# A change to a kernel

A Trainium2 kernel in raw Bass. Each change is traced through the code before it is run; then its result is given, and at the end why.

## The inputs

The reference program's inputs, by name, type and shape:

~~~text
L0_attn_x: float32 [2, 1024, 512]
L0_attn_Wq: float32 [512, 512]
L0_attn_bq: float32 [512]
L0_attn_Wk: float32 [128, 512]
L0_attn_bk: float32 [128]
L0_attn_Wv: float32 [128, 512]
L0_attn_bv: float32 [128]
L0_attn_Wo: float32 [512, 512]
L0_attn_bo: float32 [512]
L0_ffn_gate_w: float32 [1408, 512]
L0_ffn_up_w: float32 [1408, 512]
L0_ffn_down_w: float32 [512, 1408]
L0_ffn_gate_s: float32 [1408]
L0_ffn_up_s: float32 [1408]
L0_ffn_down_s: float32 [512]
~~~

## The kernel

This version passes the check below. Parts that the changes do not touch are left out, as marked.

~~~python
import itertools
from contextlib import ExitStack
import numpy as np
import concourse.bass as bass
import concourse.mybir as mybir
F32 = mybir.dt.float32
F32R = mybir.dt.float32r
BF16 = mybir.dt.bfloat16
ALU = mybir.AluOpType
ACT = mybir.ActivationFunctionType
AX = mybir.AxisListType
B, T, D = 2, 1024, 512
NKV, HD, F = 8, 16, 1408
KT = D // 128
FI = F // 128
NG = B * NKV
LEAD = 4
NP_ = 9
QPART = (0, 1, 0)
KPART = (0, 0, 1)
KEPT = 6
NC_ = 16 * len(KPART)
class Count:
    def __init__(self, sem):
        self.sem, self.v, self.after = sem, 0, {}
    def next(self, key=None, n=1):
        self.v += n
        self.after[key] = self.v
        return self.sem, n
    def at(self, key=None):
        return self.sem, self.after.get(key, 1)
class Once:
    def __init__(self, e):
        self.e, self.passed = e, {}
    def wait_ge(self, sem, value):
        if value > self.passed.get(sem, 0):
            self.passed[sem] = value
            self.e.wait_ge(sem, value)
class Blank:
    def __getattr__(self, name):
        return lambda *a, **k: self
    def __enter__(self):
        return self
    def __exit__(self, *a):
        return False
    def __lt__(self, other):
        return True
def post_ln_layer(nc, xT_d, x_d, wqk_d, wv_d, bqk_d, bv_d, wo_d, bo_d, wf_d, gs_d, us_d, ds_d,
                  cos_d, sin_d, id_d, sel_d, out_d):
    mscr = nc.dram_tensor("mscr", [2, 2, 4, 512], F32, kind="Internal").ap()
    pscr = nc.dram_tensor("pscr", [2 * 5, 2, 128, 1024], F32, kind="Internal").ap()
    vscr = nc.dram_tensor("vscr", [8, 256, 1024], F32, kind="Internal").ap()
    tscr = nc.dram_tensor("tscr", [3, 512, 512], F32, kind="Internal").ap()
    rscr = nc.dram_tensor("rscr", [8, 8, 1024], F32, kind="Internal").ap()
    with ExitStack() as ctx:
        def sb(name, shape, dt=F32):
            return ctx.enter_context(nc.sbuf_tensor(name, shape, dt))
# ... lines 58 to 71 left out
        ve = sb("ve", [128, 2, 4])
        nmx = sb("nmx", [128, 2, 32])
        msp = sb("msp", [128, 32], F32R)
        mrow = sb("mrow", [128, 2, 32])
# ... lines 76 to 81 left out
        A = sb("A", [128, 17152])
# ... lines 83 to 92 left out
        NB_ = 9216 + 512 * (NP_ - 1) + 2208 + 1024 + 6144 + 1024
# ... lines 94 to 96 left out
        def at(name, off, shape, dt=F32):
            return nc.alloc_sbuf_tensor_at(name, shape, dt, offset=base + off)
        sel = at("sel", base_a - base + 4 * 14720, [128, 6, 128], F32R)
        hi_r = [at(f"hi_r{i}", base_a - base + 4 * (11264 + 1024 * i), [128, 1024], F32R) for i in range(2)]
        lo_r = [at(f"lo_r{i}", base_a - base + 4 * (9216 + 1024 * i), [128, 1024], F32R) for i in range(2)]
        in_a = lambda c: base_a - base + 4 * c
        xl = at("xl", in_a(3072), [128, 2, KT, 512], F32R)
        xh = [at(f"xh{j}", in_a(13824 + 512 * j) if j < 6 else 86656 + 2048 * (j - 6), [128, 512], F32R)
              for j in range(8)]
        wl = [at(f"wl{m}", in_a(512 * m), [128, KT, 128], F32R) for m in range(5)]
        wh = [at(f"wh{m}", p, [128, KT, 128], F32R)
              for m, p in enumerate((84608, in_a(2048), in_a(0), in_a(512), 82560))]
        xh0 = [at(f"xh0{j}", 66176 + 2048 * j, [128, 512], F32R) for j in range(8)]
        xl0 = [at(f"xl0{j}", base_x - base + 2048 * j, [128, 512], F32R) for j in range(8)]
        wh0 = {m: at(f"wh0{m}", 82560 + 4096 * (m - 1), [128, KT, 128], F32R) for m in (1, 2, 3)}
        wl0 = {m: at(f"wl0{m}", 84608 + 4096 * (m - 1), [128, KT, 128], F32R) for m in (1, 2, 3)}
        ath = [at(f"ath{k}", in_a(3072 + 1024 * k), [128, 1024], F32R) for k in range(KT)]
        atl = [at(f"atl{k}", 66176 + 4096 * k, [128, 1024], F32R) for k in range(KT)]
        woh = at("woh", in_a(13824), [128, KT, 512], F32R)
        wol = at("wol", base_wo - base, [128, KT, 512], F32R)
        o = 0
        Qt, Kt = [], []
        for i in range(3):
            Qt.append(at(f"Qt{i}", 4 * o, [128, 2, 1024], F32R))
            Kt.append(at(f"Kt{i}", 4 * o + 8192, [128, 1024], F32R))
            o += 3072
        Pb = [Bn[:, o + 512 * i:o + 512 * i + 512] for i in range(NP_ - 1)] + [P8[:, :]]
        o += 512 * (NP_ - 1)
        Vflat = Bn[:, o:o + 2208]
        Vp = Bn[:, o:o + 2176].rearrange("p (b t v c) -> p b t v c", b=B, t=8, v=NKV)
        vo = o
        o += 2208
        pvs = [Bn[:, o + 512 * i:o + 512 * i + 512] for i in range(2)]
        o += 1024
        AT = [Bn[:, o + 1024 * i:o + 1024 * i + 1024] for i in range(6)]
        o += 6144
        RB = Bn[:, o:o + 1024]
        o += 1024
        assert o == NB_
        PSA = ctx.enter_context(nc.psum_tensor("PSA", [128, 4, 512], F32))
        PS2 = ctx.enter_context(nc.psum_tensor("PS2", [128, 3, 512], F32))
        PV = ctx.enter_context(nc.psum_tensor("PV", [128, 512], F32))
        sg = [at("sg0", 8192, [128, 512])[:, :], at("sg1", 28672, [128, 512])[:, :]]
        hTx = [[at(f"hT{p}{i}", 2048 * (2 * i + j), [128, 512], F32R) for j, p in enumerate("hl")] for i in range(2)]
        x1Tx = [[at(f"x1T{p}{n}", o + 8192 * j, [128, KT, 512], F32R) for j, p in enumerate("hl")]
                for n, o in enumerate((12288, 32 * ((base_a + 8223) // 32) - base))]
        hTz = [[at(f"hz{p}{i}", (12288 + 4096 * i if i < 4 else in_a(12800 + 1024 * (i - 4))) + 2048 * j, [128, 512], F32R)
                for j, p in enumerate("hl")] for i in range(KEPT)]
        wplace = ([32768, 34816, 10240] + [53248, 55296, 30720] + [74368, 76416, 78464] + [80512, 94848]
                  + [36864 + 2048 * j for j in range(8)] + [57344 + 2048 * j for j in range(4)]
                  + [in_a(7680 + 512 * j) for j in range(10)])
        wr = [[at(f"wr{i}_{j}", wplace[3 * i + j], [128, 512], F32R) for j in range(3)] for i in range(FI)]
        ath1 = [at(f"ath1{k}", in_a(12800 + 1024 * k), [128, 1024], F32R) for k in range(KT)]
        atl1 = [at(f"atl1{k}", 66176 + 4096 * ((4 + k) % 6), [128, 1024], F32R) for k in range(KT)]
        woh1 = [at(f"woh1{k}", p, [128, 512], F32R)
                for k, p in enumerate((in_a(6160), in_a(6672), 90752, 92800))]
        yt = [at(f"yt{j}", 12288 + 4096 * j, [128, 1024])[:, :] for j in range(2)]
        x1Tf = [at("x1Tf0", 10240, [128, KT, 512]), at("x1Tf1", 36864, [128, KT, 512])]
        hTf = [at(f"hTf{i}", 30720 + 2048 * i, [128, 512])[:, :] for i in range(3)]
        zzf = at("zzf", 30720 + 14336, [128, 4, 512])
        lowsum, lowf = at("lowsum", 80512, [128, 512])[:, :], at("lowf", 78464, [128, 512])[:, :]
        x1 = [x1a[:, :, :], x1b[:, :, :]]
        def zz(x, t):
            return A[:, 512 * t:512 * t + 512] if x else zzf[:, t, :]
        def pair_of(tile, j):
            return tile[:, 2 * j:2 * j + 2, :].rearrange("p j c -> p (j c)")
        def bank(i):
            return PS2[:, i, :] if i < 3 else PV[:, :]
        def cols_of(i, h):
            return [t[:, 512 * h:512 * h + 512] for t in (qraw[i], qrots[i], cosT, sinT)]
        def h_parts(q):
            return hTx[q % 2] if q < 4 * FI - KEPT else hTz[q - 4 * FI + KEPT]
        counts = []
        def count(name):
            counts.append(Count(ctx.enter_context(nc.semaphore(name))))
            return counts[-1]
        def counts_of(name, keys):
            return {k: count(f"{name}{k}") for k in keys}
        landed = counts_of("l_", (
            [f"xT{h}{k}" for h in range(2) for k in range(KT)] + [f"wq{m}" for m in range(5)]
            + ["bqk", "sel", "sin0", "cos0", "sin1", "cos1", "wv", "bv", "id", "wo", "bo", "ds", "gs", "us"]
            + [f"x{b}{part}" for b in range(B) for part in range(4)] + ["xTb0", "xTb1"]
            + [f"wf{i}" for i in range(FI)] + ["wo2", "wo3"]))
        parts_out = counts_of("parts_out", range(2))
        swapped_in = counts_of("swapped_in", range(2))
        rows_in = counts_of("rows_in", range(3))
        max_in = counts_of("max_in", range(3))
        max_out = counts_of("max_out", range(2))
        num_out = counts_of("num_out", range(2))
        num_in = counts_of("num_in", range(2))
        den_in, rec_out, rec_in = count("den_in"), count("rec_out"), count("rec_in")
        x1_out = counts_of("x1_out", range(1, 4))
        x1_in = counts_of("x1_in", range(1, 4))
        out_out = counts_of("out_out", range(2))
        wr_in = {(i, p): count(f"wr_in{i}_{p}") for i in range(FI) for p in range(2)}
        pe_first, pe_pick = count("pe_first"), count("pe_pick")
        pe_proj, pe_val, pe_max = count("pe_proj"), count("pe_val"), count("pe_max")
        pe_score, pe_pv, pe_out = count("pe_score"), count("pe_pv"), count("pe_out")
        pe_flag, pe_turn, pe_gate, pe_down = count("pe_flag"), count("pe_turn"), count("pe_gate"), count("pe_down")
        act_ev, act_hi, act_pick = count("act_ev"), count("act_hi"), count("act_pick")
        act_split, act_exp, act_pv = count("act_split"), count("act_exp"), count("act_pv")
        act_silu, act_h, act_x, act_parts = count("act_silu"), count("act_h"), count("act_x"), count("act_parts")
        dve_const, dve_rope, dve_lo, dve_pick = count("dve_const"), count("dve_rope"), count("dve_lo"), count("dve_pick")
        dve_val, dve_ms, dve_rec = count("dve_val"), count("dve_ms"), count("dve_rec")
        dve_max = counts_of("dve_max", range(3))
        dve_y, dve_st, dve_x1, dve_flag = count("dve_y"), count("dve_st"), count("dve_x1"), count("dve_flag")
        dve_gate, dve_h, dve_x, dve_z = count("dve_gate"), count("dve_h"), count("dve_x"), count("dve_z")
        dve_out, dve_turn, dve_parts = count("dve_out"), count("dve_turn"), count("dve_parts")
        pool_ms = count("pool_ms")
        pool_one, pool_cs, pool_rope = count("pool_one"), count("pool_cs"), count("pool_rope")
        pool_split, pool_xb, pool_at = count("pool_split"), count("pool_xb"), count("pool_at")
        pool_low, pool_ve, pool_add = count("pool_low"), count("pool_ve"), count("pool_add")
        U = 16 * NG
        SPLIT = U - 12
        HELD = 4 * FI - KEPT
        stream = [(n, qt, g) for n in range(NG) for qh in range(2) for qt in range(4 * qh, 4 * qh + 4)
                  for g in (2, 0, 3, 1)]
        jobs = [(0, 1), (0, 2), (0, 3), (1, 4), (1, 0), (1, 1), (1, 2), (1, 3)]
        project_at = {(1, 10): 2, (4, 10): 3, (5, 2): 4, (6, 2): 5, (8, 2): 6, (8, 10): 7}
        rope_end = {(0, 2): (0, "h0"), (0, 4): (0, "h1"), (0, 5): (0, "out"),
                    (0, 6): (1, "rope"), (0, 10): (1, "h0"), (0, 12): (1, "h1"), (0, 13): (1, "out")}
        for at_u, j in project_at.items():
            u0 = 16 * at_u[0] + at_u[1] + 8
            rope_end.update({divmod(u0, 16): (j, "h0"), divmod(u0 + 2, 16): (j, "h1"), divmod(u0 + 3, 16): (j, "out")})
        values_at = (2, 10)
        out_at = {(10, 2): 0, (10, 10): 1, (11, 2): 2, (11, 10): 3}
        norm_at = {(10, 10): 0, (11, 2): 1, (11, 10): 2}
        recip_at = {(2, 13): 0, (4, 13): 1, (6, 5): 2, (8, 5): 3, (10, 5): 4, (12, 5): 5, (14, 5): 6}
        divide_at = {divmod(16 * n + v + 6, 16): kc for (n, v), kc in recip_at.items()}
        gather_at = {(n, {0: 13}.get(n, 5)): n + 2 for n in range(NG - 2)}
        x_at = {(part // 2, 8 * (part % 2)): (0, part) for part in range(4)}
        x_at.update({(2 + part // 2, 5 + 8 * (part % 2)): (1, part) for part in range(4)})
        ffn_at, low_at = {}, {}
        for i in range(FI):
            ffn_at.setdefault(divmod((181, 184, 189, 192, 204, 205, 207, 209, 221, 223, 228)[i], 16), []).append(i)
            low_at.setdefault(divmod(180 + 8 * (1, 1, 2, 3, 4, 4, 5, 5, 6, 6, 7)[i], 16), []).append(i)
        before_flag = 508
        crosswise = (0, 2, 1, 3)
        def p_index(c):
            return c % NP_ if c < 4 * SPLIT else (c + 4) % (NP_ - 1)
        p_user, p_before = {}, {}
        for c in range(4 * U):
            p_before[c] = p_user.get(p_index(c))
            p_user[p_index(c)] = c
        def slot_of(k):
            return k % 3 if k <= 20 else (k + (k >= before_flag)) % 2
        def by_halves(k):
            return k >= 24
        def last_steps(hh):
            return sorted({slot_of(k): k for k in range(16 * hh, 16 * hh + 16)}.values())
        def joined(hh):
            return hh >= 1
        def apart(hh):
            return 1 <= hh < 2 * NG - 1
        def low_max(hh):
            return (pool_ms if apart(hh) else dve_ms).at(("low", hh))
        def whole(hh):
            if joined(hh):
                return [dve_ms.at(("join", hh))]
            return [dve_max[slot_of(k)].at(k) for k in last_steps(hh)]
        def slot_pair(s):
            return PSA[:, 2 * s:2 * s + 2, :] if s < 2 else PS2[:, 0:2, :]
        score_bank = {}
        for c in range(4 * SPLIT):
            score_bank[c] = len(score_bank) % 3
        oldest = len(score_bank)
        last_ring = [oldest % 3, (oldest + 1) % 3, (oldest + 2) % 3, 4, 5]
        for i, (u, g) in enumerate(itertools.product(range(SPLIT, U), crosswise)):
            score_bank[4 * u + g] = last_ring[i % 5]
        def score_tile(i):
            return PS2[:, i, :] if i < 3 else PSA[:, i - 4, :]
        def free_banks(u):
            last = score_bank[4 * u + 1]
            return (last + 1) % 3, last
        def ffn_slots(x):
            if x:
                order = [("turn", 0), ("turn", 1), 0, 1, *range(3, FI + 6), ("out", 0), ("out", 1), FI + 6,
                         ("out", 2), ("out", 3), *range(FI + 7, 4 * FI)]
            else:
                order = [("turn", 0), ("turn", 1)]
                for q in range(4 * FI):
                    tb, i = divmod(q, FI)
                    order += [q, *([("out", 2 * q - 6), ("out", 2 * q - 5)] if q in (3, 4) else ())]
                    order += [("turn", 2 * tb + 2 + (i == 6))] if i in (4, 6) and tb < 3 else []
            slots = {what: (513 + j) % 2 for j, what in enumerate(order)}
            if x:
                slots["turn", 1] = slots["turn", 0]
            return slots
        def stays(x):
            return HELD if x else 4 * FI - 2
        def gate_pairs(x, tb, i, j, k):
            if x:
                return [(wr[i][j][:, 128 * k:128 * k + 128], t[:, k, :]) for t in x1Tx[tb % 2]]
            return [(wf[:, i, j, 128 * k:128 * k + 128], x1Tf[tb % 2][:, k, :])]
        def gate_bank(x, q, j):
            if x and q == 2:
                return PS2[:, score_bank[4 * U - 3 + j], :]
            return PSA[:, 2 * ffn_slots(x)[q] + j, :]
        def fill_series():
            return {u: 2 for u in range(U - 8, U)}
        def steps_done(u):
            return min(2 * LEAD + 16 + 2 * (u + 1), len(stream))
        def tensor(e):
            w = Once(e)
            bank_free, slot_free = [None] * 6, [None] * 3
            first_half_free = [None] * 3
            def clear(point):
                if point:
                    w.wait_ge(*point)
            def product(ps, b, m, h, k, first, last, done=None):
                if b == 0 and m in (0, 4):
                    w.wait_ge(*landed[f"wq{m}"].at())
                    w.wait_ge(*landed[f"xT{h}{k}"].at())
                    pairs = [(wqk[:, m, k, :], xT[:, h, k, :])]
                elif b == 0:
                    w.wait_ge(*pool_split.at(("x0", h, k)))
                    w.wait_ge(*pool_split.at(("w0", m)))
                    pairs = [(v[m][:, k, :], t[4 * h + k][:, :]) for v, t in ((wh0, xh0), (wl0, xh0), (wh0, xl0))]
                else:
                    w.wait_ge(*pool_split.at(("x", h)))
                    w.wait_ge(*pool_split.at(("w", m)))
                    hi, lo = xh[4 * h + k][:, :], xl[:, h, k, :]
                    pairs = [(wh[m][:, k, :], hi), (wl[m][:, k, :], hi), (wh[m][:, k, :], lo)]
                for i, (v, t) in enumerate(pairs):
                    end = i == len(pairs) - 1
                    op = e.matmul(ps, v, t, start=first and i == 0, stop=last and end)
                    if end and done:
                        op.then_inc(*done)
            def fill(i, h, *ks):
                for k in ks:
                    done = pe_first.next((i, h)) if k == KT - 1 else None
                    product(PSA[:, 2 * i + h, :], 0, (4, 0)[i], h, k, k == 0, k == KT - 1, done)
            def pick(i, h, m0, ps, point):
                w.wait_ge(*point)
                w.wait_ge(*act_pick.at("sel"))
                c = slice(512 * h, 512 * h + 512)
                e.matmul(ps, sel[:, m0, :], hi_r[i][:, c], start=True, stop=False)
                e.matmul(ps, sel[:, m0 + 1, :], lo_r[i][:, c], start=False, stop=True).then_inc(
                    *pe_pick.next((i, h, m0)))
            def project_half(j, h, i, ks):
                b, m = jobs[j]
                clear(bank_free[i])
                for k in ks:
                    done = pe_proj.next((b, m, h)) if k == KT - 1 else None
                    product(bank(i), b, m, h, k, k == 0, k == KT - 1, done)
                if ks[-1] == KT - 1:
                    bank_free[i] = act_ev.at((b, m, h))
            def value_rows(b, t, i, ks=range(KT)):
                h = t // 4
                w.wait_ge(*landed["wv"].at())
                if b == 0:
                    for k in range(KT):
                        w.wait_ge(*landed[f"xT{h}{k}"].at())
                else:
                    w.wait_ge(*landed[f"xTb{h}"].at())
                clear(bank_free[i])
                c = slice(128 * (t % 4), 128 * (t % 4) + 128)
                for k in ks:
                    op = e.matmul(bank(i)[:, c], xT[:, h, k, c], wv[:, k, :], start=(k == 0), stop=(k == KT - 1))
                if t % 4 == 3 and k == KT - 1:
                    op.then_inc(*pe_val.next((b, h)))
                    bank_free[i] = dve_val.at((b, h))
            def maxima_half(j):
                if j >= 2 * len(stream):
                    return
                k, h = divmod(j, 2)
                n, qt, g = stream[k]
                s = slot_of(k)
                clear(first_half_free[s] if h == 0 and first_half_free[s] else slot_free[s])
                if h == 0:
                    if n == 0:
                        for point in first_rows[qt // 4]:
                            w.wait_ge(*point)
                    else:
                        w.wait_ge(*rows_in[n % 3].at(n))
                p = 64 * (g // 2)
                op = e.matmul(slot_pair(s)[:, h, :], Qt[n % 3][p:p + NC_, g % 2, 128 * qt:128 * qt + 128],
                              Kt[n % 3][p:p + NC_, 512 * h:512 * h + 512], start=True, stop=True)
                if h == 0 and by_halves(k):
                    op.then_inc(*pe_max.next((k, 0)))
                if h == 1:
                    op.then_inc(*pe_max.next(k))
                    slot_free[s] = dve_max[s].at(k)
                    first_half_free[s] = dve_max[s].at((k, 0)) if by_halves(k) else None
            def scores(u, g):
                n, v = divmod(u, 16)
                qh, kt = divmod(v, 8)
                c = 4 * u + g
                i = score_bank[c]
                clear(bank_free[i])
                w.wait_ge(*max_in[n % 3].at(2 * n + qh))
                if n == 0:
                    for point in first_rows[qh]:
# ... lines 390 to 440 left out
            def flag_sum():
                s = before_flag % 2
                clear(slot_free[s])
                w.wait_ge(*dve_flag.at("max"))
                w.wait_ge(*dve_const.at())
                e.matmul(slot_pair(s)[0:1, 0, 0:1], lowb[:, :], ones[:, :], start=True, stop=True).then_inc(*pe_flag.next())
                slot_free[s], first_half_free[s] = dve_flag.at("flag"), None
# ... lines 448 to 508 left out
            def feed_forward(x):
                series = fill_series() if x else {}
                done = 0
                bank_free[4], bank_free[5] = first_half_free[0] or slot_free[0], slot_free[0]
                for u in range(SPLIT, U):
                    for g in crosswise:
                        scores(u, g)
                    if x and u in (SPLIT, SPLIT + 2):
                        turn_rows(x, 0, (u - SPLIT) // 2)
                    for _ in range(series.get(u, 0)):
                        gate_products(x, 0, done, done + 1)
# ... lines 520 to 533 left out
                for q in range(2 if x else 0, 4 * FI):
                    tb, i = divmod(q, FI)
                    if not x or q >= 4:
                        gate_products(x, q, 0, 16 if x else 8)
                    first_out = FI + 5 if x else 3
# ... lines 539 to 573 left out
            def advance(times):
                for _ in range(times):
                    maxima_half(next(halves))
            def pick_last(a):
                clear(bank_free[3])
                pick(1, 1, 2 + 2 * a, bank(3), pool_cs.at("lo"))
                bank_free[3] = act_pick.at(("q", 1, a))
# ... lines 581 to 600 left out
            def background(u):
# ... lines 602 to 608 left out
                if at_u in out_at:
                    t2 = out_at[at_u]
                    out_project(False, 0, t2, [bank(i) for i in pair], [bank_free[i] for i in pair])
                    for j, i in enumerate(pair):
                        bank_free[i] = dve_y.at((False, 0, 2 * t2 + j))
            for u in range(SPLIT):
                at_u = divmod(u, 16)
                for g in range(4):
# ... lines 617 to 640 left out
        def scalar(e):
            w = Once(e)
            def load(dst, src, name):
                e.dma_start(dst, src).then_inc(*landed[name].next(n=16))
            def evacuate_last():
                raw, qrot, _, _ = cols_of(1, 1)
                w.wait_ge(*pe_first.at((1, 1)))
                w.wait_ge(*landed["bqk"].at())
                e.activation(raw, PSA[:, 3, :], ACT.Identity, bias=bqk[:, 0:1]).then_inc(*act_ev.next(("first", 1, 1)))
            def swap_last():
                raw, qrot, _, _ = cols_of(1, 1)
                w.wait_ge(*act_ev.at(("first", 1, 1)))
                for p in (0, 64):
                    e.copy(qrot[64 - p:128 - p, :], raw[p:p + 64, :]).then_inc(*act_ev.next("swapped"))
            def round_first(i, h, point):
                w.wait_ge(*point)
                e.copy(hi_r[i][:, 512 * h:512 * h + 512], cols_of(i, h)[0]).then_inc(*act_hi.next(("first", i, h)))
            def place(dst, src, point, key):
                w.wait_ge(*point)
                e.copy(dst, src).then_inc(*act_pick.next(key))
            def round_w(m):
                w.wait_ge(*landed[f"wq{m}"].at())
                e.copy(wh0[m][:, :, :], wqk[:, m]).then_inc(*act_split.next(("w0", m)))
            def round_x(*js):
                for j in js:
                    h, k = divmod(j, KT)
                    w.wait_ge(*landed[f"xT{h}{k}"].at())
                    e.copy(xh0[j][:, :], xT[:, h, k, :]).then_inc(*act_split.next(("x0", h, k)))
# ... lines 669 to 679 left out
            def round_half(j, h):
                c = slice(512 * h, 512 * h + 512)
                w.wait_ge(*pool_rope.at((j, "rope")))
                e.copy(qrots[j % 2][:, c].bitcast(F32R), qraw[j % 2][:, c]).then_inc(*act_hi.next((j, h)))
            def exponent(u, g):
                c = 4 * u + g
                w.wait_ge(*pe_score.at(c))
                if p_before[c] is not None:
                    w.wait_ge(*pe_pv.at(p_before[c] // 4))
                e.activation(Pb[p_index(c)], score_tile(score_bank[c]), ACT.Exp, scale=0.25).then_inc(*act_exp.next(c))
            def finish(u):
                if u % 8 == 7:
                    h = u // 8
                    w.wait_ge(*pe_pv.at(u))
                    if h >= 2:
                        w.wait_ge(*num_out[h % 2].at(h - 2))
                    e.copy(pvs[h % 2], PV[:, :]).then_inc(*act_pv.next(h))
# ... lines 697 to 708 left out
            def free_of_attention():
                w.wait_ge(*pe_pv.at(U - 1))
                w.wait_ge(*num_out[0].at(2 * NG - 2))
                w.wait_ge(*num_out[1].at(2 * NG - 1))
# ... lines 713 to 732 left out
            def round_x1(tb, *ks):
                for k in ks:
                    w.wait_ge(*x1_in[tb].at())
                    hi, lo = x1Tx[tb % 2]
                    e.copy(hi[:, k, :], lo[:, k, :].bitcast(F32)).then_inc(*act_x.next(("x", tb, k)))
            def round_rows(k):
                w.wait_ge(*pool_at.at(4 + k))
                for i in ((8,), (9,), (9, 10), (10,))[k]:
                    for p in range(2):
                        w.wait_ge(*wr_in[i, p].at())
                e.copy(ath1[k][:, :], AT[(4 + k) % 6]).then_inc(*act_parts.next(("rows", k)))
            def round_out(k):
                w.wait_ge(*landed["wo3"].at())
                w.wait_ge(*pool_at.at(7))
                for p in range(2):
                    w.wait_ge(*wr_in[4, p].at())
                e.copy(woh1[k][:, :], wo[:, k, :]).then_inc(*act_parts.next(("out", k)))
            def feed_forward(x):
                for u in range(SPLIT, U):
                    for g in crosswise:
                        exponent(u, g)
# ... lines 754 to 806 left out
            evacuate_raw(1, 1, 3)
            for u in range(SPLIT):
                at_u = divmod(u, 16)
                for g in range(4):
# ... lines 811 to 829 left out
        def vector(e):
            w = Once(e)
            before_ln = []
            def turn_pairs(i, h):
                raw, qrot, cos, sin = cols_of(i, h)
                ps, m = PSA[:, 2 * i + h, :], (4, 0)[i]
                w.wait_ge(*pe_first.at((i, h)))
                w.wait_ge(*landed["bqk"].at())
                w.wait_ge(*landed[f"sin{h}"].at())
                w.wait_ge(*landed[f"cos{h}"].at())
                for p in (0, 64):
                    e.scalar_tensor_tensor(out=qrot[64 - p:128 - p, :], in0=ps[p:p + 64, :], scalar=bqk[p:p + 64, m:m + 1],
                                           in1=sin[p:p + 64, :], op0=ALU.add, op1=ALU.mult).then_inc(
                        *dve_rope.next(("swap", i, h)))
                e.scalar_tensor_tensor(out=raw, in0=ps, scalar=bqk[:, m:m + 1], in1=cos, op0=ALU.add, op1=ALU.mult).then_inc(
                    *dve_rope.next(("cos", i, h)))
                w.wait_ge(*dve_rope.at(("cos", i, h)))
                e.tensor_tensor(raw, raw, qrot, ALU.subtract).then_inc(*dve_rope.next((i, h)))
            def low_first(i, h):
                c = slice(512 * h, 512 * h + 512)
                w.wait_ge(*act_hi.at(("first", i, h)))
                e.tensor_tensor(lo_r[i][:, c], cols_of(i, h)[0], hi_r[i][:, c].bitcast(F32), ALU.subtract).then_inc(
                    *dve_lo.next((i, h)))
            def place(dst, src, point, key):
                w.wait_ge(*point)
                e.tensor_copy(dst, src).then_inc(*dve_pick.next(key))
            def add_values(b, h, i):
                w.wait_ge(*pe_val.at((b, h)))
                w.wait_ge(*landed["bv"].at())
                w.wait_ge(*pool_one.at())
                e.tensor_tensor(
                    Vp[:, b, 4 * h:4 * h + 4, :, 0:HD], bank(i).rearrange("p (t v c) -> p t v c", t=4, v=NKV),
                    bv[:, :].rearrange("p (o v c) -> p o v c", o=1, v=NKV).to_broadcast([128, 4, NKV, HD]),
                    ALU.add).then_inc(*dve_val.next((b, h)))
            def maximum(k, halves=(0, 1)):
# ... lines 865 to 871 left out
                if by_halves(k):
                    for h in halves:
                        w.wait_ge(*pe_max.at((k, 0) if h == 0 else k))
                        col = nmx[:, hh % 2, c0 + 16 * (h == 0):c0 + 16 * (h == 0) + 1]
                        e.tensor_reduce(col, slot_pair(s)[:, h, :], AX.X, ALU.max, negate=True).then_inc(
                            *dve_max[s].next((k, 0) if h == 0 else k))
                else:
                    w.wait_ge(*pe_max.at(k))
                    e.tensor_reduce(nmx[:, hh % 2, c0:c0 + 1], slot_pair(s), AX.XY, ALU.max, negate=True).then_inc(
                        *dve_max[s].next(k))
                if 1 in halves and k % 16 == 15 and not apart(hh):
# ... lines 883 to 890 left out
            def join_max(hh):
                for k in last_steps(hh):
                    w.wait_ge(*dve_max[slot_of(k)].at(k))
                top, rest = (nmx[:, hh % 2, c:c + 16].rearrange("p (g t) -> p g t", t=4)[:, :, (2 if hh == 1 else 0):4]
                             for c in (0, 16))
                e.tensor_tensor(top, top, rest, ALU.min).then_inc(*dve_ms.next(("join", hh)))
            def split_max(hh):
                top = nmx[:, hh % 2, 0:16]
                for point in whole(hh):
                    w.wait_ge(*point)
# ... lines 901 to 906 left out
            def turn_max(hh):
                w.wait_ge(*low_max(hh))
                if hh >= 2:
                    w.wait_ge(*max_out[hh % 2].at(hh - 2))
                e.transpose(mrow[:, hh % 2, :], msp[:, :].bitcast(F32)).then_inc(*dve_ms.next(("turn", hh)))
            def reciprocal(kc):
                w.wait_ge(*den_in.at(kc))
                if kc >= 1:
                    w.wait_ge(*rec_out.at(kc - 1))
                e.reciprocal(rn[:, :], dn[:, :]).then_inc(*dve_rec.next(kc))
            def measure_rows(src, points, key):
                for point in points + before_ln:
                    w.wait_ge(*point)
                for j, row in enumerate(src):
                    e.bn_stats(st[:, j, :], row).then_inc(*dve_st.next(("stats", key)))
                w.wait_ge(*dve_st.at(("stats", key)))
                for j in range(len(src)):
                    e.bn_aggr(mv[:, j, :], st[:, j, :]).then_inc(*dve_st.next(("aggr", key)))
            def scale_rows(rows, key, done, done_key):
                w.wait_ge(*pool_ve.at(("pow", key)))
                for j, row in enumerate(rows):
                    e.tensor_scalar(row, row, mv[:, j, 0:1], ve[:, 1, j:j + 1], ALU.subtract, ALU.mult).then_inc(
                        *done.next(done_key))
                before_ln[:] = [done.at(done_key)]
            def rows_of(b, t2):
                return [x1[b][:, 2 * t2 + j, :] for j in range(2)]
            def first_norm(x, b, t2):
                key = (x and b == 1, b, t2)
                measure_rows(rows_of(b, t2), [dve_y.at((x and b == 1, b, 2 * t2 + 1))], key)
                scale_rows(rows_of(b, t2), key, dve_x1, key)
            def add_rows(x, b, t2, banks):
                for j, row in enumerate(rows_of(b, t2)):
                    w.wait_ge(*pe_out.at((x, b, 2 * t2 + j)))
                    w.wait_ge(*pool_xb.at((b, 7)))
                    e.tensor_tensor(row, row, banks[j], ALU.add).then_inc(*dve_y.next((x, b, 2 * t2 + j)))
# ... lines 942 to 952 left out
            def turn_blocks(b, t2, y, *points):
                w.wait_ge(*dve_x1.at((b == 1, b, t2)))
                for point in points:
                    w.wait_ge(*point)
                for j in range(2):
                    e.transpose(y[:, 512 * j:512 * j + 512], x1[b][:, 2 * t2 + j, :]).then_inc(
                        *dve_turn.next((2 * b + t2 // 2, t2 % 2)))
# ... lines 960 to 963 left out
                out = sg[q % 2]
                if not x:
                    free_of_attention()
                    out = hTf[q % 3]
                    if q >= 3:
                        w.wait_ge(*pe_down.at((x, q - 3)))
                e.scalar_tensor_tensor(out=out, in0=gate_bank(x, q, 1), scalar=us[:, i:i + 1], in1=sg[q % 2],
                                       op0=ALU.mult, op1=ALU.mult).then_inc(*dve_gate.next((x, q)))
            def free_of_attention():
                w.wait_ge(*act_exp.at(4 * U - 1))
                w.wait_ge(*pe_pv.at(U - 1))
                w.wait_ge(*num_out[0].at(2 * NG - 2))
                w.wait_ge(*num_out[1].at(2 * NG - 1))
            def low_h(q):
                if q >= HELD:
                    w.wait_ge(*pe_gate.at((True, 3 * FI - 1)))
                    w.wait_ge(*pe_out.at((True, 1, 7)))
                    for i in (8, 9):
                        for p in range(2):
                            w.wait_ge(*wr_in[i, p].at())
                elif q >= 2:
                    w.wait_ge(*pe_down.at((True, q - 2)))
                hi, lo = h_parts(q)
                w.wait_ge(*act_h.at(q))
                e.tensor_tensor(lo[:, :], sg[q % 2], hi[:, :].bitcast(F32), ALU.subtract).then_inc(*dve_h.next((True, q)))
            def low_x1(tb, *ks):
                for k in ks:
                    hi, lo = x1Tx[tb % 2]
                    w.wait_ge(*act_x.at(("x", tb, k)))
                    w.wait_ge(*x1_in[tb].at())
                    e.tensor_tensor(lo[:, k, :], lo[:, k, :].bitcast(F32), hi[:, k, :].bitcast(F32),
                                    ALU.subtract).then_inc(*dve_x.next(("x", tb, k)))
            def low_rows(k):
                w.wait_ge(*act_parts.at(("rows", k)))
                e.tensor_tensor(atl1[k][:, :], AT[(4 + k) % 6], ath1[k][:, :].bitcast(F32), ALU.subtract).then_inc(
                    *dve_parts.next(("rows", k)))
            def low_out(k):
                w.wait_ge(*act_parts.at(("out", k)))
                e.tensor_tensor(wol[:, k, :], wo[:, k, :], woh1[k][:, :].bitcast(F32), ALU.subtract).then_inc(
                    *dve_parts.next(("out", k)))
            def scale_down(x, tb):
                w.wait_ge(*pe_down.at((x, tb * FI + FI - 1)))
                w.wait_ge(*landed["ds"].at())
                if x:
                    for i in range(2):
                        for p in range(2):
                            w.wait_ge(*wr_in[i, p].at())
                for t in range(4):
                    if tb >= 1:
                        w.wait_ge(*out_out[t // 2].at((x, tb - 1)))
                    e.tensor_tensor(zz(x, t), bank(t), ds[:, :], ALU.mult).then_inc(*dve_z.next((x, "scale", tb, t)))
            def add_x1(x, tb):
                for t in range(4):
                    w.wait_ge(*dve_z.at((x, "scale", tb, t)))
                    e.tensor_tensor(zz(x, t), zz(x, t), x1[tb // 2][:, 4 * (tb % 2) + t, :], ALU.add).then_inc(
                        *dve_z.next((x, "add", tb)))
                measure_rows([zz(x, t) for t in range(4)], [dve_z.at((x, "add", tb))], (x, "z", tb))
            def last_scale(x, t):
                w.wait_ge(*pe_down.at((x, "last", t)))
                w.wait_ge(*out_out[t // 2].at((x, 2)))
                e.tensor_tensor(zz(x, t), bank(t), ds[:, :], ALU.mult).then_inc(*dve_z.next((x, "scale", 3, t)))
                if t == 3:
                    w.wait_ge(*dve_z.at((x, "scale", 3, t)))
                    e.tensor_tensor(zz(x, t), zz(x, t), x1[1][:, 4 + t, :], ALU.add).then_inc(*dve_z.next((x, "last", t)))
            def last_measure(x, t):
                w.wait_ge(*(dve_z if t == 3 else pool_add).at((x, "last", t)))
                e.bn_stats(st[:, t, :], zz(x, t)).then_inc(*dve_st.next((x, "stats", t)))
                w.wait_ge(*dve_st.at((x, "stats", t)))
                e.bn_aggr(mv[:, t, :], st[:, t, :]).then_inc(*dve_st.next((x, "aggr", t)))
                if t == 3:
                    w.wait_ge(*dve_st.at((x, "aggr", t)))
                    e.tensor_scalar(ve[:, 0, t:t + 1], mv[:, t, 1:2], 1e-5, None, ALU.add).then_inc(*dve_st.next((x, "eps")))
            def last_rows(x, t):
                w.wait_ge(*pool_ve.at((x, "pow", t)))
                e.tensor_scalar(zz(x, t), zz(x, t), mv[:, t, 0:1], ve[:, 1, t:t + 1], ALU.subtract,
                                ALU.mult).then_inc(*dve_out.next((x, 3, t)))
            def feed_forward(x):
                for u in range(SPLIT, U):
                    if x and u in (SPLIT, SPLIT + 2):
                        turn_rows(0, (u - SPLIT) // 2)
                    if u == U - 9:
                        first_norm(x, 0, 3)
                    if x and u in (U - 8, U - 7):
                        turn_blocks(0, u - U + 10, pair_of(wo, u - U + 8), landed["wo2"].at())
                if x:
                    gate(x, 0)
                    gate(x, 1)
                    low_h(0)
                    low_h(1)
                    reciprocal(7)
                    gate(x, 2)
                else:
                    reciprocal(7)
                for q in range(2 if x else 0, 4 * FI):
                    tb, i = divmod(q, FI)
                    if not x or q >= 3:
                        gate(x, q)
                    if x:
                        low_h(q)
                    if tb >= 1 and i == 1:
                        add_x1(x, tb - 1)
                    if tb >= 1 and i == 2:
                        scale_rows([zz(x, t) for t in range(4)], (x, "z", tb - 1), dve_out, (x, tb - 1))
                    if x and q in (8, 9, 19, 20, 30, 31):
                        first = 2 * (q in (9, 20, 31))
                        low_x1(1 + (q >= 19) + (q >= 30), first, first + 1)
                    if x and q in (8, 9):
                        low_rows(q - 8)
                    if x and q == 10:
                        low_rows(2)
                        low_rows(3)
                    if x and 12 <= q < 12 + KT:
                        low_out(q - 12)
                    if x and q == 17:
                        for j in range(2):
                            turn_blocks(1, j, yt[j], pe_gate.at((x, FI - 1)))
                    if x and q == 18:
                        for j in range(2):
                            turn_blocks(1, 2 + j, pair_of(wo, j), pe_out.at((x, 1, 7)))
                    first_out = FI + 5 if x else 3
                    if q in (first_out, first_out + 1):
                        for t2 in (2 * (q - first_out), 2 * (q - first_out) + 1):
                            s = ffn_slots(x)["out", t2]
                            add_rows(x, 1, t2, [PSA[:, 2 * s + j, :] for j in range(2)])
                            first_norm(x, 1, t2)
                    if i == 0 and tb >= 1:
                        scale_down(x, tb - 1)
                w.wait_ge(*landed["ds"].at())
                for point in before_ln:
                    w.wait_ge(*point)
                last_scale(x, 0)
                last_scale(x, 1)
                last_measure(x, 0)
                last_scale(x, 2)
                last_measure(x, 1)
                last_rows(x, 0)
                last_measure(x, 2)
                last_scale(x, 3)
                last_measure(x, 3)
                for t in range(1, 4):
                    last_rows(x, t)
            for i in range(3):
                for p in (32, 96):
                    e.memset(Kt[i][p:p + 18, :].bitcast(F32), 1.0).then_inc(*dve_const.next())
            e.memset(ones[:, :], 1.0).then_inc(*dve_const.next())
            e.memset(half[:, :], -0.5).then_inc(*dve_const.next())
            turn_pairs(0, 0)
            turn_pairs(1, 0)
            low_first(0, 0)
            turn_pairs(0, 1)
            low_first(1, 0)
            low_first(0, 1)
            place(Qt[0][:, 1, 0:512], bank(2), pe_pick.at((1, 0, 4)), ("q", 0, 1))
            place(Kt[0][64:64 + NC_, 512:1024], PSA[64:64 + NC_, 1, :], pe_pick.at((0, 1, 0)), ("k", 1))
            steps = itertools.count()
            for k in range(8 + LEAD):
                maximum(next(steps))
                maximum(next(steps))
                if k in (1, 6):
                    add_values(0, k // 6, 3 - k // 6)
            for u in range(SPLIT):
                at_u = divmod(u, 16)
                maximum(next(steps))
                k = next(steps)
                if at_u in norm_at:
                    first_norm(False, 0, norm_at[at_u])
                if at_u == values_at:
                    for h, i in enumerate(free_banks(u)):
                        add_values(1, h, i)
                if at_u in out_at:
                    add_rows(False, 0, out_at[at_u], [bank(i) for i in free_banks(u)])
                maximum(k)
                if at_u in recip_at:
                    reciprocal(recip_at[at_u])
                if at_u == (15, 0):
                    w.wait_ge(*pool_low.at((FI - 1, 2)))
                    e.tensor_reduce(lowb[:, :], lowsum, AX.X, ALU.max).then_inc(*dve_flag.next("max"))
                if at_u == (15, 1):
                    w.wait_ge(*pe_flag.at())
                    e.tensor_scalar(flag[0:1, 0:1], slot_pair(before_flag % 2)[0:1, 0, 0:1], 0.0, None,
                                    ALU.is_gt).then_inc(*dve_flag.next("flag"))
                if at_u == (15, 2):
                    w.wait_ge(*dve_flag.at("flag"))
            v0, passed, ln0 = [c.v for c in counts], dict(w.passed), list(before_ln)
            low_bits = e.value_load(flag[0:1, 0:1])
            with e.If(low_bits < 1):
                feed_forward(True)
            for c, v in zip(counts, v0):
                c.v = v
            w.passed, before_ln[:] = passed, ln0
            with e.Else():
                feed_forward(False)
        def gpsimd(e):
            w = Once(e)
            def low_w(m):
                w.wait_ge(*act_split.at(("w0", m)))
                e.tensor_tensor(wl0[m][:, :, :], wqk[:, m], wh0[m][:, :, :].bitcast(F32), ALU.subtract).then_inc(
                    *pool_split.next(("w0", m)))
            def low_x(*js):
                for j in js:
                    h, k = divmod(j, KT)
                    w.wait_ge(*act_split.at(("x0", h, k)))
                    e.tensor_tensor(xl0[j][:, :], xT[:, h, k, :], xh0[j][:, :].bitcast(F32), ALU.subtract).then_inc(
                        *pool_split.next(("x0", h, k)))
            def split_max(hh):
                top = nmx[:, hh % 2, 0:16]
                for point in whole(hh):
                    w.wait_ge(*point)
                w.wait_ge(*dve_ms.at(("turn", hh - 1)))
                e.tensor_copy(msp[:, 0:16], top).then_inc(*pool_ms.next(("high", hh)))
                w.wait_ge(*pool_ms.at(("high", hh)))
                e.tensor_tensor(msp[:, 16:32], top, msp[:, 0:16].bitcast(F32), ALU.subtract).then_inc(
                    *pool_ms.next(("low", hh)))
            def rope(j):
                b, m = jobs[j]
                raw, qrot = qraw[j % 2], qrots[j % 2]
                w.wait_ge(*act_ev.at((b, m, 1)))
                w.wait_ge(*swapped_in[j % 2].at(j))
                for h in range(2):
                    w.wait_ge(*landed[f"cos{h}"].at())
                    w.wait_ge(*landed[f"sin{h}"].at())
                e.tensor_tensor(raw, raw, cosT, ALU.mult).then_inc(*pool_rope.next((j, "cos")))
                e.tensor_tensor(qrot, qrot, sinT, ALU.mult).then_inc(*pool_rope.next((j, "sin")))
                w.wait_ge(*pool_rope.at((j, "sin")))
                e.tensor_tensor(raw, raw, qrot, ALU.add).then_inc(*pool_rope.next((j, "rope")))
            def low_half(j, h):
                raw, qrot = (t[j % 2][:, 512 * h:512 * h + 512] for t in (qraw, qrots))
                w.wait_ge(*act_hi.at((j, h)))
                e.tensor_tensor(raw, raw, qrot, ALU.subtract).then_inc(*pool_rope.next((j, h)))
            def split(src, hi, lo, key):
                e.tensor_copy(hi, src).then_inc(*pool_split.next(("hi", key)))
                w.wait_ge(*pool_split.at(("hi", key)))
                e.tensor_tensor(lo, src, hi.bitcast(F32), ALU.subtract).then_inc(*pool_split.next(key))
            def split_x(h, u):
                w.wait_ge(*landed[f"xTb{h}"].at())
                w.wait_ge(*pe_val.at((1, 1)))
                w.wait_ge(*pe_pv.at(u - 1))
                for k in range(KT):
                    split(xT[:, h, k, :], xh[4 * h + k][:, :], xl[:, h, k, :], ("x", h))
            def split_w(m, u):
                w.wait_ge(*landed[f"wq{m}"].at())
                w.wait_ge(*(pe_first.at(((0 if m == 4 else 1), 1)) if m in (0, 4) else pe_proj.at((0, m, 1))))
                if m in (1, 2, 3):
                    w.wait_ge(*pe_proj.at((1, (4, 0, 1)[m - 1], 1)))
                w.wait_ge(*pe_pv.at(u - 1))
                split(wqk[:, m], wh[m][:, :, :], wl[m][:, :, :], ("w", m))
            def split_at(k, u):
                w.wait_ge(*pool_at.at(k))
                w.wait_ge(*pe_proj.at((1, 3, 1)))
                w.wait_ge(*pe_pv.at(u - 1))
                split(AT[k], ath[k][:, :], atl[k][:, :], ("at", k))
            def split_wo(k, u):
                w.wait_ge(*landed["wo"].at())
                w.wait_ge(*pe_proj.at((1, 3, 1)))
                w.wait_ge(*pe_pv.at(u - 1))
                split(wo[:, k, :], woh[:, k, :], wol[:, k, :], ("wo", k))
            def add_bo(b, u):
                w.wait_ge(*landed["bo"].at())
                w.wait_ge(*pe_pv.at(u - 1))
                for t in range(8):
                    w.wait_ge(*landed[f"x{b}{t // 2}"].at())
                    e.tensor_tensor(x1[b][:, t, :], x1[b][:, t, :], bo, ALU.add).then_inc(*pool_xb.next((b, t)))
            def divide(kc):
                w.wait_ge(*rec_in.at(kc))
                w.wait_ge(*num_in[kc % 2].at(kc))
                e.tensor_tensor(AT[kc % 6], AT[kc % 6], RB, ALU.mult).then_inc(*pool_at.next(kc))
            def add_low(i, u):
                low = wf[:, i].rearrange("p j c -> p (j c)").bitcast(mybir.dt.uint16).rearrange(
                    "p (j c two) -> p j c two", j=3, two=2)
                w.wait_ge(*landed[f"wf{i}"].at())
                w.wait_ge(*pe_pv.at(u - 1))
                if i == 0:
                    w.wait_ge(*pe_out.at((False, 0, 7)))
                for j in range(3):
                    if (i, j) == (0, 0):
                        e.tensor_copy(lowsum, low[:, j, :, 0]).then_inc(*pool_low.next((i, j)))
                        continue
                    w.wait_ge(*pool_low.at((i, j - 1) if j else (i - 1, 2)))
                    e.tensor_copy(lowf, low[:, j, :, 0]).then_inc(*pool_low.next(("part", i, j)))
                    w.wait_ge(*pool_low.at(("part", i, j)))
                    e.tensor_tensor(lowsum, lowsum, lowf, ALU.add).then_inc(*pool_low.next((i, j)))
            def spread_of(n, key):
                w.wait_ge(*dve_st.at(("aggr", key)))
                w.wait_ge(*dve_const.at())
                e.tensor_scalar(ve[:, 0, 0:n], mv[:, 0:n, 1], 1e-5, None, ALU.add).then_inc(*pool_ve.next(("eps", key)))
                w.wait_ge(*pool_ve.at(("eps", key)))
                e.tensor_tensor(ve[:, 1, 0:n], ve[:, 0, 0:n], half[:, 0:n], ALU.pow).then_inc(*pool_ve.next(("pow", key)))
            def last_add(x, t):
                w.wait_ge(*dve_z.at((x, "scale", 3, t)))
                e.tensor_tensor(zz(x, t), zz(x, t), x1[1][:, 4 + t, :], ALU.add).then_inc(*pool_add.next((x, "last", t)))
            def last_spread(x, t):
# ... lines 1255 to 1302 left out
            rope(0)
            for u in range(SPLIT):
                at_u = divmod(u, 16)
                if at_u in norm_at:
# ... lines 1307 to 1348 left out
        def sync(e):
            w = Once(e)
            def load(dst, src, name):
                e.dma_start(dst, src).then_inc(*landed[name].next(n=16))
            def load_rows(h):
                for k in range(KT):
                    load(xT[:, h, k, :], xT_d[0, h, :, k, :], f"xT{h}{k}")
            def load_angles(h):
                c = slice(512 * h, 512 * h + 512)
                load(sinT[:, c], sin_d[:, c], f"sin{h}")
                load(cosT[:, c], cos_d[:, c], f"cos{h}")
            def write_parts(b, m, i, hi, lo):
                e.dma_start(pscr[5 * b + m, 0], hi).then_inc(*parts_out[i].next((b, m), 16))
                e.dma_start(pscr[5 * b + m, 1], lo).then_inc(*parts_out[i].next((b, m), 16))
            def swap_halves(j):
                b, m = jobs[j]
                w.wait_ge(*act_ev.at((b, m, 1)))
                raw, qrot = qraw[j % 2], qrots[j % 2]
                e.dma_start(qrot[0:64, :], raw[64:128, :]).then_inc(*swapped_in[j % 2].next(j, 16))
                e.dma_start(qrot[64:128, :], raw[0:64, :]).then_inc(*swapped_in[j % 2].next(j, 16))
            def parts_of(b, m):
                if b == 0 and m in (0, 4):
                    return parts_out[(4, 0).index(m)].at((b, m))
                return parts_out[jobs.index((b, m)) % 2].at((b, m))
# ... lines 1373 to 1422 left out
            def write_reciprocal(kc):
                w.wait_ge(*dve_rec.at(kc))
                e.dma_start(rscr[kc].rearrange("h (a c) -> (h a) c", c=64), rn[:, :]).then_inc(*rec_out.next(kc, 16))
            def read_reciprocal(kc):
                w.wait_ge(*rec_out.at(kc))
                if kc >= 1:
                    w.wait_ge(*pool_at.at(kc - 1))
                e.dma_start(RB, rscr[kc].rearrange("(h o) t -> h o t", o=1).to_broadcast([8, 16, 1024])).then_inc(
                    *rec_in.next(kc, 16))
            def copy_weights(i, part, *points):
                w.wait_ge(*landed[f"wf{i}"].at())
                for point in points:
                    w.wait_ge(*point)
                for j in ((0, 1), (2,))[part]:
                    e.dma_start(wr[i][j][:, :].bitcast(F32), wf[:, i, j]).then_inc(*wr_in[i, part].next(n=16))
            def write_blocks(b, t2, y):
                tb, pair = 2 * b + t2 // 2, t2 % 2
                w.wait_ge(*dve_turn.at((tb, pair)))
                out = tscr[tb - 1, 256 * pair:256 * pair + 256, :].rearrange("(j p) c -> p j c", p=128)
                e.dma_start(out, y.rearrange("p (j c) -> p j c", j=2)).then_inc(*x1_out[tb].next(pair, 16))
            def read_blocks(tb, *points):
                w.wait_ge(*x1_out[tb].at(1))
                for point in points:
                    w.wait_ge(*point)
                src = tscr[tb - 1].rearrange("(a i) (k b j) -> b i k a j", i=32, b=4, j=32)
                for g in range(4):
                    dst = x1Tx[tb % 2][1][32 * g:32 * g + 32, :, :].bitcast(F32).rearrange("p k (a j) -> p k a j", j=32)
                    e.dma_start(dst, src[g]).then_inc(*x1_in[tb].next(n=16))
            def store(x, tb, t, point, key):
                w.wait_ge(*point)
                t0 = 512 * tb + 128 * t
                e.dma_start(out_d[t0:t0 + 128, :], zz(x, t)).then_inc(*out_out[t // 2].next(key, 16))
            def feed_forward(x):
                for u in range(SPLIT, U):
                    finish(u - 1)
                    if x and u in (U - 8, U - 7):
# ... lines 1459 to 1530 left out
            swap_halves(1)
            for u in range(SPLIT):
                at_u = divmod(u, 16)
                if u % 8 == 4:
                    write_max(steps_done(u) // 16 - 1)
                if u == SPLIT - 1:
                    write_max(2 * NG - 1)
                if u >= 1:
# ... lines 1539 to 1611 left out
def kernel(**inputs):
# ... lines 1613 to 1647 left out
    args = [nc.dram_tensor(k, v.shape, mybir.dt.from_np(v.dtype), kind="ExternalInput").ap()
            for k, v in arrays.items()]
    out = nc.dram_tensor("out_dram", (B * T, D), F32, kind="ExternalOutput").ap()
# ... lines 1651 to 1654 left out
~~~

## The check

Each version is built for the chip and then run in the instruction-level simulator with its race detector on. The run must end, and the outputs must be finite and agree with the reference within bounds. A version can fail by a data race, a semaphore race, a deadlock, NaN or inf, wrong values, a read of memory that it has not written, or a refusal by the build. The simulator fills memory that was never written with NaN and refuses most reads of bytes that still belong to an earlier tile.

## Change 1, to the kernel above

~~~diff
--- before.py
+++ after.py
@@ -241,7 +241,7 @@
         def slot_of(k):
             return k % 3 if k <= 20 else (k + (k >= before_flag)) % 2
         def by_halves(k):
-            return k >= 24
+            return k >= 24 and (k % 16 != 7 or k >= 4 * SPLIT)
         def last_steps(hh):
             return sorted({slot_of(k): k for k in range(16 * hh, 16 * hh + 16)}.values())
         def joined(hh):
~~~

### Trace

1. The diff has one hunk, in `by_halves(k)`. It was true for every k >= 24. It is now false as well when `k % 16 == 7` and `k < 4 * SPLIT`. Printed users are `maxima_half` on the Tensor engine (semaphore `pe_max`, variables `slot_free` and `first_half_free`) and `maximum` on the Vector engine (columns of `nmx`, semaphores `dve_max[s]`). The slots are the PSUM pairs of `slot_pair`. `join_max` does not call `by_halves`.

2. Which k change? NG = 2*8 = 16, U = 256, SPLIT = 244, so `4 * SPLIT` = 976. `stream` has 16*2*4*4 = 512 entries, so k ends at 511 and the clause `k >= 4 * SPLIT` is never true for a real step. The changed steps are 39, 55, 71, ..., 503, that is one in each hh = k//16 from 2 to 31. Step 23 was already a whole step.

3. Can the Tensor side lose a wait or hang? For k = 39, `slot_of(39)` = 1. At h = 0, `clear(first_half_free[1] ...)` still waits for `dve_max[1].at((37, 0))`, and at h = 1 `clear(slot_free[1])` waits for `dve_max[1].at(37)`. The increment `pe_max.next((39, 0))` disappears, while `pe_max.next(39)` stays. `maximum(39)` takes the else branch and waits for `pe_max.at(39)`, which comes after both matmuls; matmuls complete in program order per the Trainium skill's TensorE page. Nothing then waits for the absent key, because both sides ask the same `by_halves`.

4. Does the next user of the slot overwrite early? After step 39, `first_half_free[1] = None` and `slot_free[1] = dve_max[1].at(39)`. For k = 41, h = 0 has no first-half point and falls to `slot_free[1]`, which waits for the whole reduction. That is stricter than before. A middle step, 263 (slot 1), and the last, 503 (slot 1), go the same way. The printed vector loops call `maximum(k)` with both halves, so the reduction is issued once. No race and no cycle show here.

5. What do the reductions write? By halves, h = 0 writes `c0 + 16` and h = 1 writes `c0`, through `c0 + 16 * (h == 0)`. A whole step writes only `nmx[:, hh % 2, c0:c0 + 1]`. The definition of c0 is in the left-out lines of `maximum`. `join_max` groups 16 columns as "(g t)" with t=4, which fits c0 = 4*g + qt % 4. Position 7 in a block of 16 is qt offset 1, g = 1, hence c0 = 5 and the first-half column 21. Whatever the exact layout, one partner column per hh is now left unwritten.

6. Who reads that column? `joined(hh)` is true for hh >= 1, so `join_max(2)` runs `e.tensor_tensor(top, top, rest, ALU.min)`, with rest being columns 16 to 31 and t from 0 to 3, since the narrowing `(2 if hh == 1 else 0)` applies to hh = 1 only. Column 21 of parity 0 is therefore an operand for hh = 2.

7. Might an earlier write cover column 21 of parity 0, giving stale but finite data? Parity 0 before hh = 2 means hh = 0, steps 0 to 15, all below 24 and all whole: they write columns 0 to 15 only. Steps 32 to 47 fill the other fifteen high columns, and step 39 skips its own. Parity 1 is alike: hh = 1 writes high columns only for steps 24 to 31 (t = 2, 3), so t = 1 is absent there too, and hh = 3 with step 55 never fills it.

8. Does an initialisation exist? The vector memsets printed before its main loop cover `Kt`, `ones` and `half`, not `nmx`. `nmx` is its own `sb` tensor. The start of the gpsimd program and fifteen lines of `maximum` are left out, so an unseen fill cannot be excluded. The narrowing for hh = 1, which steps around exactly the columns of whole steps 16 to 23, shows that those columns are treated as not holding data.

9. What follows from the read? The simulator holds NaN in those bytes. The min takes it as an operand for all partitions, and `split_max` then splits `top` towards `msp` and `mscr`. Were the bytes finite, the stale partner would only perturb a softmax shift, but there is no finite source at this first use. The call site of `join_max` is partly out of view; the apart and not-apart paths both use `whole(hh)`, which waits for `dve_ms.at(("join", hh))`, so the join must take place.

10. Ranking: semaphores and slots hold. The certain fault on every schedule is `join_max(2)` reading a never-written column of `nmx`, before any output exists. NaN on the way is the consequence and the nearest rival label. The forecast is a failure by an uninitialised read.

Verdict before the run: it reads memory that it has not written, or goes out of bounds (chance of passing: 4 in 100).

### Result

The version read memory that it had not written, or went out of bounds.

~~~text
RuntimeError: Attempt to read data for sbuf tensor nmx (id: 19) accessed memory that's partially uninitialized
~~~

## Trying a fix

Steps 5 to 7 of the trace found this fault: the `nmx` of the message is the tensor whose partner column step 39 leaves unwritten and `join_max(2)` reads. One repair is to fill that column while keeping one wait and one reduction; `maximum` knows `c0`, so it needs no guessed layout.

~~~diff
--- before.py
+++ after.py
@@ -876,4 +876,8 @@
                         e.tensor_reduce(col, slot_pair(s)[:, h, :], AX.X, ALU.max, negate=True).then_inc(
                             *dve_max[s].next((k, 0) if h == 0 else k))
+                elif k >= 24:
+                    w.wait_ge(*pe_max.at(k))
+                    e.tensor_reduce(nmx[:, hh % 2, :].rearrange("p (h c) -> p h c", c=16)[:, :, c0], slot_pair(s), AX.X,
+                                    ALU.max, negate=True).then_inc(*dve_max[s].next(k))
                 else:
                     w.wait_ge(*pe_max.at(k))
~~~

One reduction along the last axis now leaves a negated maximum per half in columns `c0` and `c0 + 16`, and `join_max` takes the minimum of both, so every operand is written for hh from 2 to 31. Waits and counts stay those of the whole step. The main risk is that the build refuses a two-column strided output for this reduction; a left-out user of the key `(k, 0)` is a smaller one. Chance of passing: 88 in 100.

The patched version passed the check.

The run confirms that every column that `join_max` reads is now written; the patched version was not run on a chip. The patch cures the fault: column `c0` receives the negated maximum of the first half and column `c0 + 16` that of the second, so both are real operands. The order is the reverse of the one in the steps by halves, which does not matter because `join_max` takes the minimum of the two. It adds no wait, and each changed step keeps one wait and one reduction, so nothing of the change is given up. The left-out definition of `c0` was not guessed at.

## Why change 1 failed

The deciding rule comes from the code: every column of `rest` needs a writer before the join, and its value must leave the min correct. Before the change, each step from 24 on ran by halves and wrote its own high column, and the `hh == 1` narrowing skipped the columns of the earlier whole steps.

On a chip (not run) the min would take whatever SBUF held. A hugely negative leftover would spoil the softmax shift, so harm is possible, though not certain on each run.

The trace in hindsight. The forecast was right, and steps 5 to 7 decided it. The recount agrees: 512 steps, 976 for `4 * SPLIT`, slot 1 for 39, 263 and 503, position 7 being the second qt with g = 1. Step 9's "would only perturb a softmax shift" is milder than the code supports, because an arbitrary leftover is unbounded. Its account of a NaN that goes through the min into `split_max` did not happen either: the simulator ended the run at the read itself. The exact column 21 in steps 5 to 7 rests on `c0`, whose definition is left out, and step 8 left a possible unseen fill open. The message rules out a fill of the whole of `nmx`; it does not name the column. The slot and semaphore findings of steps 3 and 4 fit the patched version, which keeps the same whole steps.

To carry over. When a change makes some steps write one partial result instead of two, check whether the later joining read still covers the second place, and whether that place holds a valid or neutral value for the join's operation before the first read.
